# A change to a kernel

A Trainium2 kernel in Tile. Each change is traced through the code before it is run; then its result is given, and at the end why.

## The inputs

The reference program's inputs, by name, type and shape:

~~~text
L0_attn_resid: float32 [4, 512, 512]
L0_attn_Wq: float32 [512, 512]
L0_attn_Wk: float32 [512, 128]
L0_attn_Wv: float32 [512, 128]
L0_attn_Wo: float32 [512, 512]
L0_ffn_W_gate: float32 [1376, 512]
L0_ffn_W_up: float32 [1376, 512]
L0_ffn_W_down: float32 [512, 1376]
~~~

## The kernel

This version passes the check below.

~~~python
import math
from contextlib import ExitStack
import numpy as np
import concourse.bass as bass
import concourse.tile as tile
from concourse import mybir
from concourse.bass import ts
from concourse.masks import make_identity
from concourse._compat import with_exitstack
F32 = mybir.dt.float32
AF = mybir.ActivationFunctionType
ALU = mybir.AluOpType
PSUM = bass.MemoryType.PSUM
B, T, D = 4, 512, 512
NH, NKV, DH = 32, 8, 16
FF = 1376
P = 128
NT = T // P
NK = D // P
NF = (FF + P - 1) // P
EPS = 1e-5
MASKED = -1e30
BIG = 3.0e38
HEAD_ROWS = np.array(
    [
        (4 * (4 * t + r) + 2 * u + hf) * DH + d
        for t in range(2)
        for u in range(2)
        for r in range(4)
        for hf in range(2)
        for d in range(DH)
    ]
)
KEY_ROWS = np.array([(4 * t + r) * DH + d for t in range(2) for r in range(4) for _ in range(2) for d in range(DH)])
ROTATE = [16 * hf + (d + 8) % 16 for hf in range(2) for d in range(DH)]
def rope_table():
    f = np.float32
    idx = np.arange(0, DH, 2, dtype=f) / f(DH)
    freq = f(1.0 / (2.0 * math.pi)) * np.power(f(500000.0), -idx)
    factor, lo, hi, length = f(32.0), f(1.0), f(4.0), f(1024.0)
    scaled = np.where(freq < lo / length, freq / factor, freq)
    smooth = np.clip((length * freq - lo) / (hi - lo), f(0.0), f(1.0))
    mixed = (f(1.0) - smooth) * (freq / factor) + smooth * freq
    freq = np.where((freq >= lo / length) & (freq <= hi / length), mixed, scaled).astype(f)
    phase = f(2.0 * math.pi) * np.arange(T, dtype=f)[None, :] * freq[:, None]
    cos, sin = np.cos(phase), np.sin(phase)
    row = np.arange(P)
    d = row % DH
    sign = np.where(d < DH // 2, -1.0, 1.0).astype(f)[:, None]
    first = (row % 32 < DH).astype(f)[:, None]
    return np.concatenate([cos[d % 8], sin[d % 8] * sign, first, f(1.0) - first], axis=1).astype(f)
@with_exitstack
def preln_block_kernel(
    ctx: ExitStack,
    tc: tile.TileContext,
    x: bass.AP,
    wq: bass.AP,
    wk: bass.AP,
    wv: bass.AP,
    wo: bass.AP,
    wg: bass.AP,
    wu: bass.AP,
    wd: bass.AP,
    rope: bass.AP,
    out: bass.AP,
):
    nc = tc.nc
    const = ctx.enter_context(tc.tile_pool(name="const", bufs=1))
    ln = ctx.enter_context(tc.tile_pool(name="ln", bufs=2))
    ident = const.tile([P, P], F32, name="ident")
    make_identity(nc, ident)
    neghalf = const.tile([P, NT], F32, name="neghalf")
    nc.gpsimd.memset(neghalf, -0.5)
    mask = const.tile([P, T], F32, name="mask")
    nc.gpsimd.memset(mask, 0.0)
    nc.gpsimd.affine_select(
        out=mask[:, T - P :],
        in_=mask[:, T - P :],
        compare_op=ALU.is_ge,
        fill=MASKED,
        base=0,
        pattern=[[-1, P]],
        channel_multiplier=1,
    )
    xs = [const.tile([P, NT, D], F32, name=f"x{b}") for b in range(B)]
    def load_x(b):
        nc.sync.dma_start(out=xs[b], in_=x[b].rearrange("(i p) d -> p i d", p=P))
    def load_w(t, src):
        nc.sync.dma_start(out=t, in_=src.rearrange("(k p) m -> p k m", p=P))
    def layernorm(b):
        mv = ln.tile([P, NT, 2], F32, tag="mv", name="mv")
        for i in range(NT):
            st = ln.tile([P, 6], F32, tag="st", name="st")
            nc.vector.bn_stats(st, xs[b][:, i, :])
            nc.vector.bn_aggr(mv[:, i, :], st)
        rstd = ln.tile([P, NT], F32, tag="rstd", name="rstd")
        nc.vector.tensor_scalar(rstd, mv[:, :, 1], EPS, None, ALU.add)
        nc.gpsimd.tensor_tensor(rstd, rstd, neghalf, ALU.pow)
        for i in range(NT):
            xn = ln.tile([P, D], F32, tag="xn", name="xn")
            nc.vector.tensor_scalar(xn, xs[b][:, i, :], mv[:, i, 0:1], rstd[:, i : i + 1], ALU.subtract, ALU.mult)
            yield i, xn
    def layernorm_transposed(b, pool, psum, tag):
        xnT = pool.tile([P, NK, T], F32, tag="xnT", name="xnT")
        for i, xn in layernorm(b):
            pt = psum.tile([P, NK, P], F32, tag=tag, name="pt")
            for k in range(NK):
                nc.tensor.transpose(pt[:, k, :], xn[:, ts(k, P)], ident)
            if i % 2:
                nc.vector.tensor_copy(xnT[:, :, ts(i, P)], pt)
            else:
                nc.scalar.copy(xnT[:, :, ts(i, P)], pt)
        return xnT
    ffw = ctx.enter_context(tc.tile_pool(name="ffw", bufs=1))
    wg_sb = ffw.tile([P, NK, FF], F32, name="wg_sb")
    wu_sb = ffw.tile([P, NK, FF], F32, name="wu_sb")
    with ExitStack() as att:
        aw = att.enter_context(tc.tile_pool(name="aw", bufs=1))
        work = att.enter_context(tc.tile_pool(name="work", bufs=1))
        ps_mm = att.enter_context(tc.tile_pool(name="ps_mm", bufs=2, space=PSUM))
        ps_sc = att.enter_context(tc.tile_pool(name="ps_sc", bufs=3, space=PSUM))
        ps_tr = att.enter_context(tc.tile_pool(name="ps_tr", bufs=2, space=PSUM))
        ps_av = att.enter_context(tc.tile_pool(name="ps_av", bufs=1, space=PSUM))
        wq_sb = aw.tile([P, NK, D], F32, name="wq_sb")
        wk_sb = aw.tile([P, NK, 2 * P], F32, name="wk_sb")
        wv_sb = aw.tile([P, NK, P], F32, name="wv_sb")
        wo_sb = aw.tile([P, NK, D], F32, name="wo_sb")
        rope_sb = aw.tile([P, 2 * T + 2], F32, name="rope_sb")
        cos, sin = rope_sb[:, 0:T], rope_sb[:, T : 2 * T]
        halves = [rope_sb[:, 2 * T + hf : 2 * T + hf + 1] for hf in range(2)]
        vs = [aw.tile([P, NT, NKV, 3 * DH], F32, name=f"v{n}") for n in range(2)]
        for v in vs:
            nc.gpsimd.memset(v, 0.0)
        load_x(0)
        load_w(wq_sb, wq)
        nc.sync.dma_start(out=rope_sb, in_=rope)
        load_w(wk_sb, wk)
        load_w(wv_sb, wv)
        load_x(1)
        load_w(wo_sb, wo)
        load_x(2)
        load_x(3)
        load_w(wg_sb, wg)
        load_w(wu_sb, wu)
        def rotated(ps, dst):
            rot = work.tile([P, T], F32, tag="rot", name="rot", bufs=2)
            nc.vector.stream_shuffle(rot, ps, ROTATE)
            nc.gpsimd.tensor_tensor(rot, rot, sin, ALU.mult)
            nc.vector.tensor_tensor(dst, ps, cos, ALU.mult)
            nc.gpsimd.tensor_tensor(dst, dst, rot, ALU.add)
        def project(w, m, xnT):
            ps = ps_mm.tile([P, T], F32, tag="mm", name="ps")
            for k in range(NK):
                nc.tensor.matmul(ps, lhsT=w[:, k, ts(m, P)], rhs=xnT[:, k, :], start=k == 0, stop=k == NK - 1)
            return ps
        for b in range(B):
            xnT = layernorm_transposed(b, work, ps_mm, "mm")
            ks, qs = [], []
            for t in range(2):
                kr = work.tile([P, T], F32, tag="kr", name="kr")
                rotated(project(wk_sb, t, xnT), kr)
                pair = []
                for hf in range(2):
                    kh = work.tile([P, T], F32, tag=f"k{t}{hf}", name="kh")
                    nc.vector.tensor_scalar(kh, kr, halves[hf], None, ALU.mult)
                    pair.append(kh)
                ks.append(pair)
            for m in range(4):
                q = work.tile([P, T], F32, tag="q", name="q", bufs=5)
                rotated(project(wq_sb, m, xnT), q)
                qs.append(q)
            v = vs[b % 2]
            pv = ps_mm.tile([P, NT, NKV, DH], F32, tag="mm", name="pv")
            for i in range(NT):
                for k in range(NK):
                    nc.tensor.matmul(
                        pv[:, i, :, :].rearrange("p g d -> p (g d)"),
                        lhsT=xnT[:, k, ts(i, P)],
                        rhs=wv_sb[:, k, :],
                        start=k == 0,
                        stop=k == NK - 1,
                    )
            nc.scalar.copy(
                v[:, :, :, DH : 2 * DH].rearrange("p i g d -> p (i g) d"), pv.rearrange("p i g d -> p (i g) d")
            )
            cx = work.tile([P, NK, T], F32, tag="cx", name="cx")
            for m in range(4):
                t = m // 2
                av = ps_av.tile([P, T], F32, tag="av", name="av")
                for i in range(NT):
                    n = P * (i + 1)
                    for hf in range(2):
                        ps4, p4, pT4 = [], [], []
                        for r in range(4):
                            rows = slice(32 * r, 32 * r + 32)
                            sc = ps_sc.tile([P, T], F32, tag="sc", name="sc")
                            nc.tensor.matmul(
                                sc[:, :n],
                                lhsT=qs[m][rows, ts(i, P)],
                                rhs=ks[t][hf][rows, :n],
                                start=True,
                                stop=True,
                            )
                            ps4.append(sc)
                        low = work.tile([P, 4], F32, tag="low", name="low", bufs=3)
                        total = work.tile([P, 4], F32, tag="total", name="total", bufs=3)
                        for r in range(4):
                            p = work.tile([P, T], F32, tag="p", name="p", bufs=6)
                            nc.vector.tensor_tensor_reduce(
                                out=p[:, :n],
                                in0=ps4[r][:, :n],
                                in1=mask[:, T - n :],
                                scale=-1.0 / math.sqrt(DH),
                                scalar=BIG,
                                op0=ALU.add,
                                op1=ALU.min,
                                accum_out=low[:, r : r + 1],
                            )
                            nc.scalar.activation(
                                p[:, :n],
                                p[:, :n],
                                AF.Exp,
                                bias=low[:, r : r + 1],
                                scale=-1.0,
                                accum_out=total[:, r : r + 1],
                            )
                            p4.append(p)
                        inv = work.tile([P, 4], F32, tag="inv", name="inv", bufs=3)
                        nc.vector.reciprocal(inv, total)
                        for r in range(4):
                            p = p4[r]
                            nc.gpsimd.tensor_scalar(p[:, :n], p[:, :n], inv[:, r : r + 1], 1.0, ALU.mult, ALU.mult)
                            pt = ps_tr.tile([P, T], F32, tag="tr", name="ptr")
                            for j in range(i + 1):
                                nc.tensor.transpose(pt[:, ts(j, P)], p[:, ts(j, P)], ident)
                            pT = work.tile([P, T], F32, tag="pT", name="pT", bufs=6)
                            if r % 2:
                                nc.vector.tensor_copy(pT[:, :n], pt[:, :n])
                            else:
                                nc.scalar.copy(pT[:, :n], pt[:, :n])
                            pT4.append(pT)
                        for j in range(i + 1):
                            for r in range(4):
                                nc.tensor.matmul(
                                    av[32 * r : 32 * r + 32, ts(i, P)],
                                    lhsT=v[:, j, 4 * t + r, DH * (1 - hf) : DH * (3 - hf)],
                                    rhs=pT4[r][:, ts(j, P)],
                                    start=hf == 0 and j == 0,
                                    stop=hf == 1 and j == i,
                                )
                nc.scalar.copy(cx[:, m, :], av)
            for i in range(NT):
                po = ps_mm.tile([P, D], F32, tag="mm", name="po")
                for m in range(4):
                    nc.tensor.matmul(po, lhsT=cx[:, m, ts(i, P)], rhs=wo_sb[:, m, :], start=m == 0, stop=m == 3)
                nc.vector.tensor_tensor(xs[b][:, i, :], po, xs[b][:, i, :], ALU.add)
    ffd = ctx.enter_context(tc.tile_pool(name="ffd", bufs=1))
    fwork = ctx.enter_context(tc.tile_pool(name="fwork", bufs=2))
    ps_g = ctx.enter_context(tc.tile_pool(name="ps_g", bufs=2, space=PSUM))
    ps_y = ctx.enter_context(tc.tile_pool(name="ps_y", bufs=2, space=PSUM))
    wd_sb = ffd.tile([P, NF, D], F32, name="wd_sb")
    whole = FF // P
    load_w(wd_sb[:, :whole, :], wd[: whole * P, :])
    nc.sync.dma_start(out=wd_sb[: FF - whole * P, whole, :], in_=wd[whole * P :, :])
    for b in range(B):
        xnT = layernorm_transposed(b, fwork, ps_y, "pt")
        h = fwork.tile([P, NF, T], F32, tag="h", name="h")
        for f in range(NF):
            m = min(P, FF - f * P)
            pg = ps_g.tile([P, T], F32, tag="pg", name="pg")
            pu = ps_g.tile([P, T], F32, tag="pu", name="pu")
            for ps, w in ((pg, wg_sb), (pu, wu_sb)):
                for k in range(NK):
                    nc.tensor.matmul(
                        ps[:m, :],
                        lhsT=w[:, k, f * P : f * P + m],
                        rhs=xnT[:, k, :],
                        start=k == 0,
                        stop=k == NK - 1,
                    )
            g = fwork.tile([P, T], F32, tag="g", name="g")
            nc.scalar.activation(g[:m, :], pg[:m, :], AF.Silu)
            nc.vector.tensor_tensor(h[:m, f, :], pu[:m, :], g[:m, :], ALU.mult)
        for i in range(NT):
            py = ps_y.tile([P, D], F32, tag="py", name="py")
            for f in range(NF):
                m = min(P, FF - f * P)
                nc.tensor.matmul(
                    py, lhsT=h[:m, f, ts(i, P)], rhs=wd_sb[:m, f, :], start=f == 0, stop=f == NF - 1
                )
            y = fwork.tile([P, D], F32, tag="y", name="y")
            nc.vector.tensor_tensor(y, py, xs[b][:, i, :], ALU.add)
            nc.sync.dma_start(out=out[b, ts(i, P), :], in_=y)
def kernel(**inputs):
    import concourse.bacc as _bacc
    from concourse.bass_utils import run_bass_kernel_spmd as _run
    a = {name: np.asarray(v) for name, v in inputs.items()}
    arrays = {
        "x": a["L0_attn_resid"],
        "wq": a["L0_attn_Wq"][:, HEAD_ROWS],
        "wk": a["L0_attn_Wk"][:, KEY_ROWS],
        "wv": a["L0_attn_Wv"],
        "wo": a["L0_attn_Wo"][HEAD_ROWS, :],
        "wg": a["L0_ffn_W_gate"].T,
        "wu": a["L0_ffn_W_up"].T,
        "wd": a["L0_ffn_W_down"].T,
        "rope": rope_table(),
    }
    nc = _bacc.Bacc("TRN2", target_bir_lowering=False, num_devices=1)
    sent, args = {}, []
    for name, v in arrays.items():
        v = np.ascontiguousarray(v)
        sent[f"in_{name}"] = v
        args.append(nc.dram_tensor(f"in_{name}", v.shape, mybir.dt.from_np(v.dtype), kind="ExternalInput").ap())
    args.append(nc.dram_tensor("out_0", (B, T, D), F32, kind="ExternalOutput").ap())
    with tile.TileContext(nc) as tc:
        preln_block_kernel(tc, *args)
    r = _run(nc, [sent], core_ids=[0])
    return r.results[0]["out_0"]
~~~

## The check

Each version is built for the chip and then run in the instruction-level simulator with its race detector on. The run must end, and the outputs must be finite and agree with the reference within bounds. A version can fail by a data race, a semaphore race, a deadlock, NaN or inf, wrong values, a read of memory that it has not written, or a refusal by the build. The simulator fills memory that was never written with NaN and refuses most reads of bytes that still belong to an earlier tile. Tile gives a tile its slot at its first write; tiles of one tag take their slots in the order in which the code first writes them, while other ready work may be reordered; a deadlock over slots is found when the kernel is built.

## Change 1, to the kernel above

~~~diff
--- before.py
+++ after.py
@@ -1,4 +1,5 @@
 import math
+from collections import deque
 from contextlib import ExitStack
 import numpy as np
 import concourse.bass as bass
@@ -31,8 +32,10 @@
         for d in range(DH)
     ]
 )
-KEY_ROWS = np.array([(4 * t + r) * DH + d for t in range(2) for r in range(4) for _ in range(2) for d in range(DH)])
+KEY_ROWS = np.array([(4 * t + r) * DH + d for r in range(4) for t in range(2) for d in range(DH)])
 ROTATE = [16 * hf + (d + 8) % 16 for hf in range(2) for d in range(DH)]
+SWAP = [(d + 16) % 32 for d in range(32)]
+GROUPS = [(b, m, hf) for b in range(B) for m in range(4) for hf in range(2)]
 def rope_table():
     f = np.float32
     idx = np.arange(0, DH, 2, dtype=f) / f(DH)
@@ -48,7 +51,8 @@
     d = row % DH
     sign = np.where(d < DH // 2, -1.0, 1.0).astype(f)[:, None]
     first = (row % 32 < DH).astype(f)[:, None]
-    return np.concatenate([cos[d % 8], sin[d % 8] * sign, first, f(1.0) - first], axis=1).astype(f)
+    ones = [(row % 32 == at).astype(f)[:, None] for at in (16, 0)]
+    return np.concatenate([cos[d % 8], sin[d % 8] * sign, first, f(1.0) - first, *ones], axis=1).astype(f)
 @with_exitstack
 def preln_block_kernel(
     ctx: ExitStack,
@@ -66,10 +70,15 @@
 ):
     nc = tc.nc
     const = ctx.enter_context(tc.tile_pool(name="const", bufs=1))
-    ln = ctx.enter_context(tc.tile_pool(name="ln", bufs=2))
+    work = ctx.enter_context(tc.tile_pool(name="work", bufs=1))
+    small = ctx.enter_context(tc.tile_pool(name="small", bufs=4))
+    ps_sc = ctx.enter_context(tc.tile_pool(name="ps_sc", bufs=1, space=PSUM))
+    ps_av = ctx.enter_context(tc.tile_pool(name="ps_av", bufs=1, space=PSUM))
+    ps_mm = ctx.enter_context(tc.tile_pool(name="ps_mm", bufs=3, space=PSUM))
+    ctx.enter_context(tc.manual_schedule())
     ident = const.tile([P, P], F32, name="ident")
     make_identity(nc, ident)
-    neghalf = const.tile([P, NT], F32, name="neghalf")
+    neghalf = const.tile([P, 1], F32, name="neghalf")
     nc.gpsimd.memset(neghalf, -0.5)
     mask = const.tile([P, T], F32, name="mask")
     nc.gpsimd.memset(mask, 0.0)
@@ -82,215 +91,367 @@
         pattern=[[-1, P]],
         channel_multiplier=1,
     )
-    xs = [const.tile([P, NT, D], F32, name=f"x{b}") for b in range(B)]
-    def load_x(b):
-        nc.sync.dma_start(out=xs[b], in_=x[b].rearrange("(i p) d -> p i d", p=P))
+    wq_sb = const.tile([P, NK, D], F32, name="wq_sb")
+    wk_sb = const.tile([P, NK, P], F32, name="wk_sb")
+    wv_sb = const.tile([P, NK, P], F32, name="wv_sb")
+    wo_sb = const.tile([P, NK, D], F32, name="wo_sb")
+    wd_sb = const.tile([P, NF, D], F32, name="wd_sb")
+    rope_sb = const.tile([P, 2 * T + 4], F32, name="rope_sb")
+    cos, sin = rope_sb[:, 0:T], rope_sb[:, T : 2 * T]
+    first, second, one16, one0 = (rope_sb[:, 2 * T + n : 2 * T + n + 1] for n in range(4))
+    halves = (first, second)
+    low = [const.tile([P, NT, P], F32, name=f"low{hf}") for hf in range(2)]
+    for t in low:
+        nc.gpsimd.memset(t, 0.0)
+    homes = [const.tile([P, NF, T], F32, name=f"home{n}") for n in range(3)]
+    def values(n):
+        return homes[n][:, 8:11, :].rearrange("p a c -> p (a c)").rearrange("p (j g d) -> p j g d", j=NT, g=NKV)
+    cx = [const.tile([P, T], F32, name=f"cx{m}") for m in range(4)]
+    e0 = const.tile([P, 4, T], F32, name="e0")
+    e1 = const.tile([P, 4, T], F32, name="e1")
+    e2 = const.tile([P, 4, 2 * P], F32, name="e2")
+    xnT = const.tile([P, NK, T], F32, name="xnT")
+    sc = ps_sc.tile([P, 4, T], F32, name="sc")
+    av = ps_av.tile([P, T], F32, name="av")
     def load_w(t, src):
         nc.sync.dma_start(out=t, in_=src.rearrange("(k p) m -> p k m", p=P))
-    def layernorm(b):
-        mv = ln.tile([P, NT, 2], F32, tag="mv", name="mv")
-        for i in range(NT):
-            st = ln.tile([P, 6], F32, tag="st", name="st")
-            nc.vector.bn_stats(st, xs[b][:, i, :])
-            nc.vector.bn_aggr(mv[:, i, :], st)
-        rstd = ln.tile([P, NT], F32, tag="rstd", name="rstd")
-        nc.vector.tensor_scalar(rstd, mv[:, :, 1], EPS, None, ALU.add)
+    def bank():
+        return ps_mm.tile([P, T], F32, tag="mm", name="mm")
+    xr = {}
+    def load_xr(b, i):
+        t = work.tile([P, D], F32, tag="xr", name="xr", bufs=5)
+        nc.sync.dma_start(out=t, in_=x[b, ts(i, P), :])
+        xr[b, i] = t
+    def normalise(dst, src):
+        st = small.tile([P, 6], F32, tag="st", name="st")
+        mv = small.tile([P, 2], F32, tag="mv", name="mv")
+        rstd = small.tile([P, 1], F32, tag="rstd", name="rstd")
+        nc.vector.bn_stats(st, src)
+        nc.vector.bn_aggr(mv, st)
+        nc.vector.tensor_scalar(rstd, mv[:, 1:2], EPS, None, ALU.add)
         nc.gpsimd.tensor_tensor(rstd, rstd, neghalf, ALU.pow)
-        for i in range(NT):
-            xn = ln.tile([P, D], F32, tag="xn", name="xn")
-            nc.vector.tensor_scalar(xn, xs[b][:, i, :], mv[:, i, 0:1], rstd[:, i : i + 1], ALU.subtract, ALU.mult)
-            yield i, xn
-    def layernorm_transposed(b, pool, psum, tag):
-        xnT = pool.tile([P, NK, T], F32, tag="xnT", name="xnT")
-        for i, xn in layernorm(b):
-            pt = psum.tile([P, NK, P], F32, tag=tag, name="pt")
-            for k in range(NK):
-                nc.tensor.transpose(pt[:, k, :], xn[:, ts(k, P)], ident)
-            if i % 2:
-                nc.vector.tensor_copy(xnT[:, :, ts(i, P)], pt)
+        nc.vector.tensor_scalar(dst, src, mv[:, 0:1], rstd, ALU.subtract, ALU.mult)
+    def transposed(xn, i):
+        pt = bank()
+        for k in range(NK):
+            nc.tensor.transpose(pt[:, ts(k, P)], xn[:, ts(k, P)], ident)
+        src = pt.rearrange("p (k q) -> p k q", k=NK)
+        if i % 2:
+            nc.vector.tensor_copy(xnT[:, :, ts(i, P)], src)
+        else:
+            nc.scalar.copy(xnT[:, :, ts(i, P)], src)
+    def projected(w, m):
+        ps = bank()
+        for k in range(NK):
+            nc.tensor.matmul(ps, lhsT=w[:, k, ts(m, P)], rhs=xnT[:, k, :], start=k == 0, stop=k == NK - 1)
+        return ps
+    def rotated(ps, dst):
+        rot = work.tile([P, T], F32, tag="rot", name="rot", bufs=3)
+        nc.vector.stream_shuffle(rot, ps, ROTATE)
+        nc.gpsimd.tensor_tensor(rot, rot, sin, ALU.mult)
+        nc.vector.tensor_tensor(dst, ps, cos, ALU.mult)
+        nc.gpsimd.tensor_tensor(dst, dst, rot, ALU.add)
+    def projections(b, n, early=False):
+        home, xa = homes[n], {}
+        def load(i):
+            if early:
+                xa[i] = xr[b, i]
             else:
-                nc.scalar.copy(xnT[:, :, ts(i, P)], pt)
-        return xnT
-    ffw = ctx.enter_context(tc.tile_pool(name="ffw", bufs=1))
-    wg_sb = ffw.tile([P, NK, FF], F32, name="wg_sb")
-    wu_sb = ffw.tile([P, NK, FF], F32, name="wu_sb")
-    with ExitStack() as att:
-        aw = att.enter_context(tc.tile_pool(name="aw", bufs=1))
-        work = att.enter_context(tc.tile_pool(name="work", bufs=1))
-        ps_mm = att.enter_context(tc.tile_pool(name="ps_mm", bufs=2, space=PSUM))
-        ps_sc = att.enter_context(tc.tile_pool(name="ps_sc", bufs=3, space=PSUM))
-        ps_tr = att.enter_context(tc.tile_pool(name="ps_tr", bufs=2, space=PSUM))
-        ps_av = att.enter_context(tc.tile_pool(name="ps_av", bufs=1, space=PSUM))
-        wq_sb = aw.tile([P, NK, D], F32, name="wq_sb")
-        wk_sb = aw.tile([P, NK, 2 * P], F32, name="wk_sb")
-        wv_sb = aw.tile([P, NK, P], F32, name="wv_sb")
-        wo_sb = aw.tile([P, NK, D], F32, name="wo_sb")
-        rope_sb = aw.tile([P, 2 * T + 2], F32, name="rope_sb")
-        cos, sin = rope_sb[:, 0:T], rope_sb[:, T : 2 * T]
-        halves = [rope_sb[:, 2 * T + hf : 2 * T + hf + 1] for hf in range(2)]
-        vs = [aw.tile([P, NT, NKV, 3 * DH], F32, name=f"v{n}") for n in range(2)]
-        for v in vs:
-            nc.gpsimd.memset(v, 0.0)
-        load_x(0)
-        load_w(wq_sb, wq)
-        nc.sync.dma_start(out=rope_sb, in_=rope)
-        load_w(wk_sb, wk)
-        load_w(wv_sb, wv)
-        load_x(1)
-        load_w(wo_sb, wo)
-        load_x(2)
-        load_x(3)
-        load_w(wg_sb, wg)
-        load_w(wu_sb, wu)
-        def rotated(ps, dst):
-            rot = work.tile([P, T], F32, tag="rot", name="rot", bufs=2)
-            nc.vector.stream_shuffle(rot, ps, ROTATE)
-            nc.gpsimd.tensor_tensor(rot, rot, sin, ALU.mult)
-            nc.vector.tensor_tensor(dst, ps, cos, ALU.mult)
-            nc.gpsimd.tensor_tensor(dst, dst, rot, ALU.add)
-        def project(w, m, xnT):
-            ps = ps_mm.tile([P, T], F32, tag="mm", name="ps")
-            for k in range(NK):
-                nc.tensor.matmul(ps, lhsT=w[:, k, ts(m, P)], rhs=xnT[:, k, :], start=k == 0, stop=k == NK - 1)
-            return ps
-        for b in range(B):
-            xnT = layernorm_transposed(b, work, ps_mm, "mm")
-            ks, qs = [], []
-            for t in range(2):
-                kr = work.tile([P, T], F32, tag="kr", name="kr")
-                rotated(project(wk_sb, t, xnT), kr)
-                pair = []
-                for hf in range(2):
-                    kh = work.tile([P, T], F32, tag=f"k{t}{hf}", name="kh")
-                    nc.vector.tensor_scalar(kh, kr, halves[hf], None, ALU.mult)
-                    pair.append(kh)
-                ks.append(pair)
-            for m in range(4):
-                q = work.tile([P, T], F32, tag="q", name="q", bufs=5)
-                rotated(project(wq_sb, m, xnT), q)
-                qs.append(q)
-            v = vs[b % 2]
-            pv = ps_mm.tile([P, NT, NKV, DH], F32, tag="mm", name="pv")
+                xa[i] = work.tile([P, D], F32, tag="xa", name="xa", bufs=3)
+                nc.sync.dma_start(out=xa[i], in_=x[b, ts(i, P), :])
+        def norm(i):
+            dst = xa[i]
+            if early:
+                dst = work.tile([P, D], F32, tag="xa", name="xa", bufs=3)
+            normalise(dst, xa[i])
+            xa[i] = dst
+        def keys():
+            kr = work.tile([P, T], F32, tag="rot", name="kr", bufs=3)
+            rotated(projected(wk_sb, 0), kr)
+            ks = work.tile([P, T], F32, tag="rot", name="ks", bufs=3)
+            nc.vector.stream_shuffle(ks, kr, SWAP)
+            for t, hf, src in ((0, 0, kr), (0, 1, ks), (1, 0, ks), (1, 1, kr)):
+                nc.gpsimd.tensor_scalar(
+                    home[:, 4 + 2 * t + hf, :], src, halves[hf], (one16, one0)[hf], ALU.mult, ALU.add
+                )
+        def vals():
+            pv = bank()
             for i in range(NT):
                 for k in range(NK):
                     nc.tensor.matmul(
-                        pv[:, i, :, :].rearrange("p g d -> p (g d)"),
+                        pv[:, ts(i, P)],
                         lhsT=xnT[:, k, ts(i, P)],
                         rhs=wv_sb[:, k, :],
                         start=k == 0,
                         stop=k == NK - 1,
                     )
             nc.scalar.copy(
-                v[:, :, :, DH : 2 * DH].rearrange("p i g d -> p (i g) d"), pv.rearrange("p i g d -> p (i g) d")
+                values(n)[:, :, :, DH : 2 * DH].rearrange("p i g d -> p (i g) d"),
+                pv.rearrange("p (a d) -> p a d", d=DH),
             )
-            cx = work.tile([P, NK, T], F32, tag="cx", name="cx")
+        def queries(m):
+            rotated(projected(wq_sb, m), home[:, m, :])
+        def begin():
+            for i in range(3):
+                load(i)
+            norm(0)
+            norm(1)
+        def tail(i):
+            transposed(xa[i], i)
+            if i == 0:
+                norm(2)
+                load(3)
+            if i == 1:
+                norm(3)
+        yield 0.0, begin
+        for i in range(NT):
+            yield 0.45, lambda i=i: tail(i)
+        yield 3.43, keys
+        yield 3.43, lambda: queries(0)
+        yield 3.6, vals
+        for m in range(1, 4):
+            yield 3.43, lambda m=m: queries(m)
+    def attended(b):
+        xn = {}
+        def outp(i):
+            po = bank()
             for m in range(4):
-                t = m // 2
-                av = ps_av.tile([P, T], F32, tag="av", name="av")
+                nc.tensor.matmul(po, lhsT=cx[m][:, ts(i, P)], rhs=wo_sb[:, m, :], start=m == 0, stop=m == 3)
+            nc.vector.tensor_tensor(xr[b, i], po, xr[b, i], ALU.add)
+            xn[i] = work.tile([P, D], F32, tag="xa", name="xa", bufs=3)
+            normalise(xn[i], xr[b, i])
+        def begin():
+            if (b, 0) not in xr:
                 for i in range(NT):
-                    n = P * (i + 1)
-                    for hf in range(2):
-                        ps4, p4, pT4 = [], [], []
-                        for r in range(4):
-                            rows = slice(32 * r, 32 * r + 32)
-                            sc = ps_sc.tile([P, T], F32, tag="sc", name="sc")
-                            nc.tensor.matmul(
-                                sc[:, :n],
-                                lhsT=qs[m][rows, ts(i, P)],
-                                rhs=ks[t][hf][rows, :n],
-                                start=True,
-                                stop=True,
-                            )
-                            ps4.append(sc)
-                        low = work.tile([P, 4], F32, tag="low", name="low", bufs=3)
-                        total = work.tile([P, 4], F32, tag="total", name="total", bufs=3)
-                        for r in range(4):
-                            p = work.tile([P, T], F32, tag="p", name="p", bufs=6)
-                            nc.vector.tensor_tensor_reduce(
-                                out=p[:, :n],
-                                in0=ps4[r][:, :n],
-                                in1=mask[:, T - n :],
-                                scale=-1.0 / math.sqrt(DH),
-                                scalar=BIG,
-                                op0=ALU.add,
-                                op1=ALU.min,
-                                accum_out=low[:, r : r + 1],
-                            )
-                            nc.scalar.activation(
-                                p[:, :n],
-                                p[:, :n],
-                                AF.Exp,
-                                bias=low[:, r : r + 1],
-                                scale=-1.0,
-                                accum_out=total[:, r : r + 1],
-                            )
-                            p4.append(p)
-                        inv = work.tile([P, 4], F32, tag="inv", name="inv", bufs=3)
-                        nc.vector.reciprocal(inv, total)
-                        for r in range(4):
-                            p = p4[r]
-                            nc.gpsimd.tensor_scalar(p[:, :n], p[:, :n], inv[:, r : r + 1], 1.0, ALU.mult, ALU.mult)
-                            pt = ps_tr.tile([P, T], F32, tag="tr", name="ptr")
-                            for j in range(i + 1):
-                                nc.tensor.transpose(pt[:, ts(j, P)], p[:, ts(j, P)], ident)
-                            pT = work.tile([P, T], F32, tag="pT", name="pT", bufs=6)
-                            if r % 2:
-                                nc.vector.tensor_copy(pT[:, :n], pt[:, :n])
-                            else:
-                                nc.scalar.copy(pT[:, :n], pt[:, :n])
-                            pT4.append(pT)
-                        for j in range(i + 1):
-                            for r in range(4):
-                                nc.tensor.matmul(
-                                    av[32 * r : 32 * r + 32, ts(i, P)],
-                                    lhsT=v[:, j, 4 * t + r, DH * (1 - hf) : DH * (3 - hf)],
-                                    rhs=pT4[r][:, ts(j, P)],
-                                    start=hf == 0 and j == 0,
-                                    stop=hf == 1 and j == i,
-                                )
-                nc.scalar.copy(cx[:, m, :], av)
-            for i in range(NT):
-                po = ps_mm.tile([P, D], F32, tag="mm", name="po")
-                for m in range(4):
-                    nc.tensor.matmul(po, lhsT=cx[:, m, ts(i, P)], rhs=wo_sb[:, m, :], start=m == 0, stop=m == 3)
-                nc.vector.tensor_tensor(xs[b][:, i, :], po, xs[b][:, i, :], ALU.add)
-    ffd = ctx.enter_context(tc.tile_pool(name="ffd", bufs=1))
-    fwork = ctx.enter_context(tc.tile_pool(name="fwork", bufs=2))
-    ps_g = ctx.enter_context(tc.tile_pool(name="ps_g", bufs=2, space=PSUM))
-    ps_y = ctx.enter_context(tc.tile_pool(name="ps_y", bufs=2, space=PSUM))
-    wd_sb = ffd.tile([P, NF, D], F32, name="wd_sb")
+                    load_xr(b, i)
+        yield 0.0, begin
+        for i in range(3):
+            yield 3.43, lambda i=i: outp(i)
+        yield 0.45, lambda: transposed(xn[0], 0)
+        yield 3.43, lambda: outp(3)
+        for i in range(1, 4):
+            yield 0.45, lambda i=i: transposed(xn[i], i)
+    wgu = {}
+    def load_f(c):
+        if c >= B * NF or c in wgu:
+            return
+        f = c % NF
+        n = min(P, FF - f * P)
+        t = work.tile([P, 2, NK, P], F32, tag="wgu", name="wgu", bufs=3)
+        for a, w in enumerate((wg, wu)):
+            load_w(t[:, a, :, :n], w[:, f * P : f * P + n])
+        wgu[c] = t
+    def hidden(b, n):
+        gs = {}
+        def half(f, a):
+            c = b * NF + f
+            if a == 0:
+                load_f(c + 2)
+            m = min(P, FF - f * P)
+            ps = bank()
+            for k in range(NK):
+                nc.tensor.matmul(
+                    ps[:m, :], lhsT=wgu[c][:, a, k, :m], rhs=xnT[:, k, :], start=k == 0, stop=k == NK - 1
+                )
+            if a == 0:
+                gs[f] = work.tile([P, T], F32, tag="g", name="g", bufs=2)
+                nc.scalar.activation(gs[f][:m, :], ps[:m, :], AF.Silu)
+            else:
+                nc.vector.tensor_tensor(homes[n][:m, f, :], ps[:m, :], gs[f][:m, :], ALU.mult)
+        for f in range(NF):
+            yield 3.43, lambda f=f: half(f, 0)
+            yield 3.43, lambda f=f: half(f, 1)
+    def down(b, n, tiles=range(NT)):
+        py = {}
+        def part(i, lo, hi):
+            if lo == 0:
+                py[i] = bank()
+            for f in range(lo, hi):
+                m = min(P, FF - f * P)
+                nc.tensor.matmul(
+                    py[i], lhsT=homes[n][:m, f, ts(i, P)], rhs=wd_sb[:m, f, :], start=f == 0, stop=f == NF - 1
+                )
+            if hi == NF:
+                nc.vector.tensor_tensor(xr[b, i], py[i], xr[b, i], ALU.add)
+                nc.sync.dma_start(out=out[b, ts(i, P), :], in_=xr[b, i])
+        for i in tiles:
+            for lo, hi in ((0, 4), (4, 8), (8, NF)):
+                yield 0.858 * (hi - lo), lambda i=i, lo=lo, hi=hi: part(i, lo, hi)
+    later = deque()
+    def do_later(n=1):
+        for _ in range(n):
+            if later:
+                later.popleft()()
+    qa = {}
+    def masked(g):
+        if g >= len(GROUPS):
+            return
+        b, m, hf = GROUPS[g]
+        qa[g] = work.tile([P, T], F32, tag="qa", name="qa", bufs=2)
+        nc.gpsimd.tensor_scalar(qa[g], homes[HOME[b]][:, m, :], halves[hf], 1.0, ALU.mult, ALU.mult)
+    def keys_of(g):
+        b, m, hf = GROUPS[g]
+        return homes[HOME[b]][:, 4 + 2 * (m // 2) + hf, :]
+    def scores(g, at):
+        if g >= len(GROUPS):
+            return
+        k, hf = keys_of(g), GROUPS[g][2]
+        for i, c in at:
+            n = P * (i + 1)
+            for r in range(4):
+                rows = slice(32 * r, 32 * r + 32)
+                nc.tensor.matmul(
+                    sc[:, r, c : c + n], lhsT=qa[g][rows, ts(i, P)], rhs=k[rows, :n], start=True, stop=True
+                )
+        for i, c in at:
+            n = P * (i + 1)
+            for r in range(4):
+                junk = work.tile([P, T], F32, tag="junk", name="junk")
+                row = 32 * r + 16 * (1 - hf)
+                nc.vector.tensor_tensor_reduce(
+                    out=junk[:, :n],
+                    in0=sc[:, r, c : c + n],
+                    in1=mask[:, T - n :],
+                    scale=-1.0,
+                    scalar=BIG,
+                    op0=ALU.add,
+                    op1=ALU.min,
+                    accum_out=low[hf][:, i, row : row + 1],
+                )
+    def lowered(g):
+        if g >= len(GROUPS):
+            return
+        pt = bank()
+        for i in range(NT):
+            nc.tensor.transpose(pt[:, ts(i, P)], low[GROUPS[g][2]][:, i, :], ident)
+        nc.vector.tensor_tensor(qa[g], qa[g], pt, ALU.add)
+    def probabilities(g, at, e, width):
+        k = keys_of(g)
+        for j, c in at:
+            for r in range(4):
+                rows = slice(32 * r, 32 * r + 32)
+                nc.tensor.matmul(
+                    sc[:, r, c : c + T - P * j], lhsT=k[rows, ts(j, P)], rhs=qa[g][rows, P * j :], start=True, stop=True
+                )
+        nc.scalar.activation(e, sc[:, :, :width], AF.Exp, scale=1.0 / math.sqrt(DH))
+        for j, c in at:
+            nc.gpsimd.affine_select(
+                out=e[:, :, c : c + P],
+                in_=e[:, :, c : c + P],
+                compare_op=ALU.is_ge,
+                fill=0.0,
+                base=0,
+                pattern=[[0, 4], [1, P]],
+                channel_multiplier=-1,
+            )
+    us = {}
+    def averages(g):
+        b, m, hf = GROUPS[g]
+        v = values(HOME[b])
+        for j, e, c in ((0, e0, 0), (1, e1, 0), (3, e1, 3 * P), (2, e2, 0)):
+            n = T - P * j
+            for r in range(4):
+                nc.tensor.matmul(
+                    av[32 * r : 32 * r + 32, P * j :],
+                    lhsT=v[:, j, 4 * (m // 2) + r, DH * (1 - hf) : DH * (3 - hf)],
+                    rhs=e[:, r, c : c + n],
+                    start=j == 0,
+                    stop=j == 2,
+                )
+        def low_half():
+            us[m] = work.tile([P, T], F32, tag="us", name="us")
+            nc.scalar.mul(cx[m], av, first)
+            nc.scalar.mul(us[m], av, second)
+        def high_half():
+            nc.vector.scalar_tensor_tensor(cx[m], av, second, cx[m], ALU.mult, ALU.add)
+            nc.vector.scalar_tensor_tensor(us[m], av, first, us[m], ALU.mult, ALU.add)
+        def inverse():
+            us[m, "r"] = work.tile([P, T], F32, tag="inv", name="inv")
+            nc.vector.stream_shuffle(us[m, "r"], us[m], SWAP)
+        def reciprocal(n):
+            r = us[m, "r"][:, ts(n, 2 * P)]
+            nc.vector.reciprocal(r, r)
+            nc.gpsimd.tensor_tensor(cx[m][:, ts(n, 2 * P)], cx[m][:, ts(n, 2 * P)], r, ALU.mult)
+        if hf == 0:
+            later.append(low_half)
+        else:
+            later.append(lambda: (high_half(), inverse()))
+            later.append(lambda: reciprocal(0))
+            later.append(lambda: reciprocal(1))
+    HOME = {0: 0, 1: 1, 2: 2, 3: 1}
+    for i in range(NT):
+        load_xr(0, i)
+    load_w(wk_sb, wk)
+    nc.sync.dma_start(out=rope_sb, in_=rope)
+    load_w(wq_sb, wq)
+    load_w(wv_sb, wv)
+    for n in range(3):
+        nc.gpsimd.memset(values(n), 1.0)
+    start = list(projections(0, 0, early=True))
+    for cost, step in start[:-3]:
+        step()
+    load_w(wo_sb, wo)
     whole = FF // P
     load_w(wd_sb[:, :whole, :], wd[: whole * P, :])
     nc.sync.dma_start(out=wd_sb[: FF - whole * P, whole, :], in_=wd[whole * P :, :])
-    for b in range(B):
-        xnT = layernorm_transposed(b, fwork, ps_y, "pt")
-        h = fwork.tile([P, NF, T], F32, tag="h", name="h")
-        for f in range(NF):
-            m = min(P, FF - f * P)
-            pg = ps_g.tile([P, T], F32, tag="pg", name="pg")
-            pu = ps_g.tile([P, T], F32, tag="pu", name="pu")
-            for ps, w in ((pg, wg_sb), (pu, wu_sb)):
-                for k in range(NK):
-                    nc.tensor.matmul(
-                        ps[:m, :],
-                        lhsT=w[:, k, f * P : f * P + m],
-                        rhs=xnT[:, k, :],
-                        start=k == 0,
-                        stop=k == NK - 1,
-                    )
-            g = fwork.tile([P, T], F32, tag="g", name="g")
-            nc.scalar.activation(g[:m, :], pg[:m, :], AF.Silu)
-            nc.vector.tensor_tensor(h[:m, f, :], pu[:m, :], g[:m, :], ALU.mult)
-        for i in range(NT):
-            py = ps_y.tile([P, D], F32, tag="py", name="py")
-            for f in range(NF):
-                m = min(P, FF - f * P)
-                nc.tensor.matmul(
-                    py, lhsT=h[:m, f, ts(i, P)], rhs=wd_sb[:m, f, :], start=f == 0, stop=f == NF - 1
-                )
-            y = fwork.tile([P, D], F32, tag="y", name="y")
-            nc.vector.tensor_tensor(y, py, xs[b][:, i, :], ALU.add)
-            nc.sync.dma_start(out=out[b, ts(i, P), :], in_=y)
+    masked(0)
+    scores(0, ((3, 0),))
+    start[-3][1]()
+    scores(0, ((2, 0), (0, 3 * P)))
+    start[-2][1]()
+    scores(0, ((1, 2 * P),))
+    start[-1][1]()
+    masked(1)
+    lowered(0)
+    def fill(steps, upto, done):
+        while steps and done + steps[0][0] / 2 <= upto:
+            cost, step = steps.popleft()
+            step()
+            done += cost
+        return done
+    def slot(b, steps):
+        steps = deque(steps)
+        total = sum(cost for cost, _ in steps)
+        gaps = 5 * 8
+        done, n = 0.0, 0
+        def gap():
+            nonlocal done, n
+            n += 1
+            done = fill(steps, total * n / gaps, done)
+        for g in range(8 * b, 8 * b + 8):
+            probabilities(g, ((0, 0),), e0, T)
+            do_later()
+            gap()
+            scores(g + 1, ((3, 0),))
+            gap()
+            probabilities(g, ((1, 0), (3, 3 * P)), e1, T)
+            do_later()
+            gap()
+            scores(g + 1, ((2, 0), (0, 3 * P)))
+            gap()
+            probabilities(g, ((2, 0),), e2, 2 * P)
+            scores(g + 1, ((1, 2 * P),))
+            masked(g + 2)
+            gap()
+            lowered(g + 1)
+            averages(g)
+        for cost, step in steps:
+            step()
+    def first_chunks(c):
+        return 0.0, lambda: (load_f(c), load_f(c + 1))
+    slot(0, [*projections(1, 1), *projections(2, 2), first_chunks(0)])
+    do_later(len(later))
+    slot(1, [*attended(0), *hidden(0, 0), *down(0, 0)])
+    do_later(len(later))
+    slot(2, [*projections(3, 1), *attended(1), *hidden(1, 0), *down(1, 0)])
+    do_later(len(later))
+    slot(3, [*attended(2), *hidden(2, 2), *down(2, 2, range(2))])
+    do_later(len(later))
+    rest = list(down(2, 2, range(2, NT)))
+    last = list(attended(3))
+    for steps in (last[:4], rest[:3], last[4:6], rest[3:], last[6:], hidden(3, 0), down(3, 0)):
+        for cost, step in steps:
+            step()
 def kernel(**inputs):
     import concourse.bacc as _bacc
     from concourse.bass_utils import run_bass_kernel_spmd as _run
~~~

### Trace

1. The hunks in order.
 - Tables: `KEY_ROWS` shrinks to 128 entries; `SWAP`, `GROUPS` and two one-hot `rope` columns are added.
 - Pools: `work`, `small`, `ps_sc`, `ps_av` and `ps_mm` are opened at the top, and `tc.manual_schedule()` is entered.
 - Const tiles: weights, `low`, three `homes`, `cx[0..3]`, `e0..e2`, `xnT`, and the PSUM tiles `sc` and `av`.
 - Residual tiles: `xs` goes; tag `xr` (bufs 5) is loaded by `load_xr`.
 - Layer norm, projections and attended output become step generators; tag `xa` has 3 bufs and `rot` has 3.
 - FFN: gate and up weights stream through `wgu` (bufs 3), and the hidden activations go into `homes`.
 - Attention: scores, a transposed minimum, transposed probabilities, and ones columns beside the values.
 - Driver: four `slot` calls, then a hand-ordered tail.

2. Space. The const tiles come to 512 + 32 + 2048 + 8192 + 2048 + 2048 + 8192 + 22528 + 4128 + 4096 + 67584 + 8192 + 8192 + 8192 + 4096 + 8192 = 158272 bytes. `work` takes xr 10240, rot 6144, xa 6144, wgu 12288, g 4096, qa 4096, and junk, us and inv 2048 each, 49152 in all. `small` takes 384. The total is 207808 bytes against the roughly 208 KiB that the Trainium skill's "SBUF — State Buffer" leaves usable, so it fits with about 5,000 bytes over. PSUM is 4 + 1 + 3 = 8 banks, exactly full.

3. Do the value tiles hold ones where `averages` reads them? `homes[n][:, 8:11, :]` is 1536 floats, and 4·8·48 = 1536. `memset(values(n), 1.0)` precedes `vals`, which writes only columns 16:32. For hf 0 the slice 16:48 is values then ones; for hf 1 the slice 0:32 is ones then values. `hidden(0, 0)` destroys the ones of home 0 after batch 0 is finished, and `HOME` never sends attention there again. Home 1 serves batches 1 and 3 and no `hidden` call touches it between them. This closes.

4. The lowered maximum. For hf 0, `row = 32r + 16`, and the key tile adds `one16`, which is 1 at row%32 = 16; for hf 1 it is row 0 with `one0`. `low` is zeroed first, and its other columns are never written. `qa` is zero at that row until `lowered` adds the transposed tile, so the first scores are unaffected. The signs agree: the accumulated value is minus the maximum, added before the exponential's scale.

5. PSUM groups. `sc[:, r, ...]` gives each 32-row tile its own bank. This satisfies the warning in the Trainium skill's "PSUM — Partial Sum Buffer" about different row tiles in one bank. In `av`, j = 0 writes all 512 columns of each quadrant with `start`; j = 1, 3, 2 then add to written columns. In the call for `e1`, `sc` receives 384 columns at 0 and 128 at 384, so the whole width is written before the activation reads it.

6. Engines of the new operands: GpSimd touches only `homes`, `qa`, `e`, `rot`, `cx` and `inv`, all SBUF. Each reader of `av` or `sc` is ScalarE or VectorE.

7. Small tags under code order. `keys` holds kr, rot and ks: three of `rot`. `outp(0..2)` takes the three `xa` slots, and `transposed(xn[0], 0)` precedes `outp(3)`. `load_f(c + 2)` follows the last use of chunk c - 1, so three `wgu` slots suffice. The code is arranged so that each release stands before the next first write.

8. Does `cx` survive until `attended` reads it? Slot 1: `attended(0)` costs 15.52, `hidden` 75.46 and `down` 37.75, total 128.73, so 3.22 per gap. At gap 4 the limit is 12.87, and `outp(3)` is taken at 10.74 + 1.715 = 12.46. All four run in g = 8, before the `low_half` of group 8 runs in g = 9. Good there.

9. Slot 2 puts `projections(3, 1)`, cost 22.55, first; the total is 151.28, so 3.78 per gap. g = 16 ends at gap 5, limit 18.9, before any `outp`. In g = 17 the first `do_later()` runs `nc.scalar.mul(cx[m], av, first)` with m = 0 for batch 2. `outp(0)` of batch 1 needs 22.55 + 1.715 = 24.27 and is taken at gap 7 (26.5). It therefore reads batch 2's unnormalised half in `cx[0]`. Tile preserves that code order, so batch 1 would come out finite and wrong.

10. Tag `xr` over time. Tiles in order: batch 0 is 0–3, batch 1 is 4–7, batch 2 is 8–11, batch 3 is 12–15. Batch 1's loads in slot 2 follow `down(0, 0)`, and batch 2's in slot 3 follow `down(1, 0)`, so slots are free there. Slot 3 ends with `down(2, 2, range(2))`, which retires only `xr[2, 0]` and `xr[2, 1]`. `xr[2, 2]` and `xr[2, 3]` are still live.

11. The tail runs `last[:4]` first: `begin`, `outp(0)`, `outp(1)`, `outp(2)`. `(3, 0)` is not in `xr`, so `begin` calls `load_xr` four times. Two live tiles plus four new ones is six against `bufs=5`. The first three loads find slots; `load_xr(3, 3)` does not.

12. Who frees a slot for it? `xr[2, 2]` is last read by `nc.sync.dma_start(out=out[b, ts(i, P), :], in_=xr[b, i])` in `rest[:3]`, issued after `last[:4]` and on the same sync queue as the load. The load waits for that store's completion, and the store stands behind the load. `xr[2, 3]` is freed later still, in `rest[3:]`. Under `manual_schedule` with code order kept, nothing can break this; a free reordering by the scheduler could lift the store ahead.

13. Two faults stand. The slot cycle on `xr` is met at the build, provided the manual schedule keeps the written order, as its name and the care in step 7 suggest. If the order is instead relaxed, the `cx[0]` overwrite of step 9 remains and gives wrong values. The forecast is a deadlock over `xr` slots, with wrong values as the alternative.

Verdict before the run: it deadlocks (chance of passing: 4 in 100).

### Result

The version deadlocked.

~~~text
DeadlockException: Deadlock detected!
Tile xr_4844 (needed by I-4845, InstDMACopy from kernel.py::123) is waiting for a slot of tag 'xr' (without tag= or offset=, a tile's tag is its name) of pool 'work' (bufs=5); all of that tag's slots are held by xr_3806, xr_3808, xr_4838, xr_4840, xr_4842.
Tile mm_4946 (needed by I-4947, InstMatmult from kernel.py::137) is waiting for a slot of tag 'mm' (without tag= or offset=, a tile's tag is its name) of pool 'ps_mm' (bufs=3); all of that tag's slots are held by mm_4911, mm_4926, mm_4940.
If the tiles on a line above must be live at the same time, raise bufs= for their tag or give some of them another tag.
  line 477, in kernel: with tile.TileContext(nc) as tc:
~~~

## Trying a fix

Steps 11 and 12 hold: `xr_4844` is `xr[3, 3]`; `xr_3806` and `xr_3808` are batch 2's tiles 2 and 3, `xr_4838` to `xr_4842` batch 3's first three. The `mm` line follows from it. Step 9's `cx[0]` overwrite also needs repair: both orders run new work too early.

~~~diff
--- before.py
+++ after.py
@@ -444,5 +444,5 @@
     slot(1, [*attended(0), *hidden(0, 0), *down(0, 0)])
     do_later(len(later))
-    slot(2, [*projections(3, 1), *attended(1), *hidden(1, 0), *down(1, 0)])
+    slot(2, [*attended(1), *hidden(1, 0), *projections(3, 1), *down(1, 0)])
     do_later(len(later))
     slot(3, [*attended(2), *hidden(2, 2), *down(2, 2, range(2))])
@@ -450,5 +450,5 @@
     rest = list(down(2, 2, range(2, NT)))
     last = list(attended(3))
-    for steps in (last[:4], rest[:3], last[4:6], rest[3:], last[6:], hidden(3, 0), down(3, 0)):
+    for steps in (rest[:3], last[:4], last[4:6], rest[3:], last[6:], hidden(3, 0), down(3, 0)):
         for cost, step in steps:
             step()
~~~

With `rest[:3]` first, one old `xr` plus four new makes five. In slot 2 `outp(3)` comes at gap 4, before `cx[0]` changes. `projections(3, 1)` follows the last read of `xnT` by `hidden(1, 0)` and ends at gap 30, in g = 21, before `masked(24)` in g = 22. That deadline is the new risk, but the count meets it. No memory is added. A further hidden fault remains possible. Chance of passing: 90 in 100.

The patched version passed the check.

The run confirms that both reordered joints build and compute correctly; the patched version was not run on a chip. The patch cures the slot cycle. No run tested the slot 2 reorder alone, so that hunk is not proven. It gives up the down-projection tile between `outp(2)` and `transposed(xn[0], 0)`, and puts all four loads behind the store where only the fourth needed it. By the count, moving just `load_xr(3, 3)` behind `rest[:3]` would also serve.

## Why change 1 failed

A load that waits for a slot must not stand ahead, on its own queue, of the store that frees it. That, with five slots for tag `xr`, decides the case; both come from the code. That the written order is kept under `tc.manual_schedule()` is inferred from the name and fits the message. Before the change, `xs` held a const tile for each batch, so no residual load waited for a slot.

Step 9's rule: every read of `cx[m]` by `outp` must precede the next batch's `low_half` in code order, since Tile preserves the order as written. Before, the attention and output projection of one batch stood in the code ahead of those of the next.

On a chip. The build stops while the instructions are being ordered, so no program exists and nothing reaches a chip.

The trace in hindsight. The forecast of a deadlock was right. Steps 10 to 12 decided it.

Step 6 is false: "GpSimd touches only `homes`, `qa`, `e`, `rot`, `cx` and `inv`"; it also writes `low`, `rstd`, `neghalf` and `mask`, and reads `rope_sb`, all SBUF. Step 7 is false as worded: "each release stands before the next first write"; `xr` breaks it, as step 11 shows.

Step 9's second fault recounts correctly (22.55 + 1.715 = 24.27, taken at gap 7) but was not run by itself. The patched version lacks it: with `attended(1)` first, `outp(3)` needs 12.46 and is taken at gap 4 (15.1), inside g = 16, before `low_half`.

To carry over. When hand-ordered steps share a tag with fixed `bufs`, count the live tiles at every joint between phases, the tail included, and check that the instruction freeing the needed slot does not stand behind the waiting one on the same queue or depend on it in another way.
